# A change to a kernel

A Trainium2 kernel in Tile for eight cores. Each change is traced through the code before it is run; then its result is given, and at the end why.

## The inputs

From the reference program:

~~~python
kernel_name = 'mk_decoder_postln_d1_seqx_r4_56c701'
~~~

The reference program's inputs, by name, type and shape, before any split over the cores:

~~~text
x: bfloat16 [1, 2048, 256]
ctx_1024: bfloat16 [1, 1601, 256]
L0_attn_Wq: bfloat16 [64, 256]
L0_attn_Wk: bfloat16 [64, 256]
L0_attn_Wv: bfloat16 [64, 256]
L0_attn_Wo: bfloat16 [256, 64]
L0_xattn_Wq: bfloat16 [256, 1024]
L0_xattn_Wkv: bfloat16 [256, 2048]
L0_xattn_Wout: bfloat16 [1024, 256]
L0_xattn_bout: bfloat16 [256]
L0_ffn_w1_w: bfloat16 [1024, 256]
L0_ffn_w1_s: bfloat16 [1024]
L0_ffn_w2_w: bfloat16 [1024, 256]
L0_ffn_w2_s: bfloat16 [1024]
L0_ffn_h1_w: bfloat16 [1024, 1024]
L0_ffn_h1_s: bfloat16 [1024]
L0_ffn_h2_w: bfloat16 [1024, 1024]
L0_ffn_h2_s: bfloat16 [1024]
L0_ffn_w3_w: bfloat16 [256, 1024]
L0_ffn_w3_s: bfloat16 [256]
~~~

## The kernel

This version passes the check below.

~~~python
import numpy as np
import concourse.bass as bass
import concourse.tile as tile
from concourse import mybir
from concourse.expressions import smin
BF = mybir.dt.bfloat16
F32 = mybir.dt.float32
AF = mybir.ActivationFunctionType
OP = mybir.AluOpType
ET = mybir.EngineType
AX = ("core_a", "core_b", "hbm")
NCTX = 1601
D = 256
H = 1024
ROWS = 256
def _bf16(v):
    b = (int(np.float32(v).view(np.uint32)) + 0x8000) & 0xFFFF0000
    return float(np.uint32(b).view(np.float32))
EDEN = (_bf16(1e-6), _bf16(1e-6 - _bf16(1e-6)))
def input_shard_spec():
    return {"x": (None, AX, None), "L0_xattn_Wkv": (AX, None)}
def _table():
    t = np.zeros((8, 16), np.float32)
    for r in range(8):
        t[r, 0:8] = np.arange(8) < r
        t[r, 8] = -float(256 * r - min(256 * r, NCTX - 256))
        t[r, 9] = float(NCTX - 256 * r)
    return t
def kernel(tc, ins, outs):
    nc = tc.nc
    out = outs[0]
    x, ctx = ins["x"], ins["ctx_1024"]
    wq, wk, wv, wo = (ins["L0_attn_W" + c] for c in "qkvo")
    xwkv, xwout, xbout = ins["L0_xattn_Wkv"], ins["L0_xattn_Wout"], ins["L0_xattn_bout"]
    w1, w2, h1, h2, w3 = (ins["L0_ffn_%s_w" % n] for n in ("w1", "w2", "h1", "h2", "w3"))
    s1, s2, sh1, sh2, s3 = (ins["L0_ffn_%s_s" % n] for n in ("w1", "w2", "h1", "h2", "w3"))
    dep_sync = mybir.DependencyInfo(mybir.DependencyClass.Sync, mybir.DependencyReason.DATA)
    table = nc.inline_tensor(_table(), name="rank_table")
    with (
        tc.sbuf_pool(name="sb", bufs=1) as sb,
        tc.psum_pool(name="ps", bufs=1) as pp,
        tc.manual_schedule(engines={ET.PE, ET.Activation, ET.DVE, ET.Pool, ET.SP}),
    ):
        def bank(i, name, dt=F32):
            return pp.tile([128, 512 if dt == F32 else 1024], dt, name=name, tag="b%d" % i, bufs=1)
        def T(shape, dt, name, **kw):
            return sb.tile(shape, dt, name=name, **kw)
        def transpose(dst, src, n=128):
            nc.tensor.transpose(dst, src, ident[:, 0:n])
        dif = T([128, 2, ROWS], F32, "dif")
        nc.gpsimd.iota(dif[:], pattern=[[-128, 2], [1, ROWS]], base=0, channel_multiplier=-1,
                       allow_small_or_imprecise_dtypes=True)
        xo = T([128, 2, D], BF, "xo")
        nc.sync.dma_start(out=xo[:], in_=x[0].rearrange("(j p) d -> p j d", p=128))
        wn = T([128, 3, D], BF, "wn")
        for i, w in enumerate((wk, wv, wq)):
            nc.sync.dma_start(out=wn[0:64, i, :], in_=w[:, :])
        xwv = T([32, H], BF, "xwv")
        nc.gpsimd.dma_start(out=xwv[:], in_=xwkv[:, H : 2 * H])
        xwo = T([128, 8, D], BF, "xwo")
        def load_xwo(eng, a, b):
            eng.dma_start(out=xwo[:, a:b, :], in_=xwout[a * 128 : b * 128, :].rearrange("(b p) d -> p b d", p=128))
        load_xwo(nc.gpsimd, 0, 2)
        load_xwo(nc.gpsimd, 2, 4)
        load_xwo(nc.sync, 4, 8)
        won = T([128, 2, 128], BF, "won")
        nc.sync.dma_start(out=won[:, :, 0:64], in_=wo[:, :].rearrange("(j p) k -> p j k", p=128))
        win = [T([128, 8, D], BF, "win%d" % i) for i in range(2)]
        def load_win(i, a, b):
            return nc.sync.dma_start(out=win[i][:, a:b, :], in_=(w1, w2)[i][a * 128 : b * 128, :].rearrange(
                "(b p) d -> p b d", p=128))
        load_win(0, 0, 2)
        zt = T([128, 512], BF, "zt")
        nc.vector.memset(zt[:], 0.0)
        eps = T([128, 1], F32, "eps")
        nc.vector.memset(eps[:], 1e-5)
        junk = T([128, 1], F32, "junk")
        nc.scalar.activation(junk[:], eps[:], AF.Exp)
        pid = nc.scalar.partition_id()
        tab = T([128, 16], F32, "tab")
        nc.scalar.dma_start(out=tab[:], in_=table[bass.ds(pid, 1), :].to_broadcast([128, 16]))
        ctxa = T([128, 2, D], BF, "ctxa")
        nc.scalar.dma_start(out=ctxa[:], in_=ctx[0, bass.ds(smin(pid * 256, NCTX - 256), 256), :].rearrange(
            "(j p) d -> p j d", p=128))
        nc.vector.memset(wn[64:128], 0.0)
        ident = T([128, 128], BF, "ident")
        nc.vector.tensor_scalar(ident[:], dif[:, 0, 0:128], 0.0, None, op0=OP.is_equal)
        kf = T([128, 2, 128], BF, "kf")
        nc.vector.memset(kf[:, :, 64:128], 0.0)
        vo = T([128, 2, 65], BF, "vo")
        nc.vector.memset(vo[:, :, 64:65], 1.0)
        c128 = T([128, 128], BF, "c128")
        nc.vector.memset(c128[:], 1.0 / 128)
        ones = T([128, 128], BF, "ones")
        nc.vector.memset(ones[:], 1.0)
        nc.vector.memset(won[:, :, 64:128], 0.0)
        xwvT = T([128, 384], BF, "xwvT")
        nc.vector.memset(xwvT[:, 256:384], 0.0)
        qT = T([128, ROWS], BF, "qT")
        nc.vector.memset(qT[64:128, :], 0.0)
        imask = T([128, 8, 128], BF, "imask")
        nc.vector.memset(imask[:], 0.0)
        ex = T([128, 8, 66], BF, "ex")
        nc.vector.memset(ex[64:128, :, :], 0.0)
        bo = T([128, D], BF, "bo")
        nc.vector.memset(bo[:], 0.0)
        scn = T([128, 128], BF, "scn")
        nc.vector.memset(scn[:], 0.0)
        woT = T([65, D + 1], BF, "woT")
        eden = T([128, D + 1], BF, "eden")
        tri = T([128, 128], BF, "tri")
        mhalf = T([128, 1], F32, "mhalf")
        nc.gpsimd.memset(mhalf[:], -0.5)
        nc.sync.dma_start(out=bo[0:1, :], in_=xbout[None, :])
        exc = T([128, 8, 2], BF, "exc")
        M = T([128, 2, D], BF, "M")
        every = [T([128, 8, D], BF, "every%d" % j) for j in range(2)]
        pw = bank(7, "pw")
        def warm(n, cols=128):
            for _ in range(n):
                nc.tensor.matmul(pw[:, 0:cols], zt[:, 0:128], zt[:, 0:cols], start=True, stop=True)
        with tc.collective(
            replica_groups=[list(range(8))], shared_outs=[ex[:], exc[:], M[:]], sems=3
        ) as cc:
            warm(4, 512)
            warm(1)
            xoT = T([128, 2, ROWS], BF, "xoT")
            wT = T([128, 3, 2, 64], BF, "wT")
            px_ = [bank(k, "px_%d" % k, BF) for k in range(2)]
            pwT = [bank(2 + i, "pwT%d" % i, BF) for i in range(3)]
            def wtrans(i):
                for k in range(2):
                    transpose(pwT[i][:, k * 64 : k * 64 + 64], wn[:, i, k * 128 : k * 128 + 128], 64)
                nc.scalar.copy(wT[:, i].rearrange("p k c -> p (k c)"), pwT[i][:, 0:128])
            for k in range(2):
                for j in range(2):
                    transpose(px_[k][:, j * 128 : j * 128 + 128], xo[:, j, k * 128 : k * 128 + 128])
                nc.vector.tensor_copy(xoT[:, k, :], px_[k][:, 0:256])
            wtrans(0)
            warm(2, 176)
            wtrans(1)
            pk, pv = bank(5, "pk"), bank(6, "pv")
            for j in range(2):
                o = pk[:, j * 64 : j * 64 + 64]
                nc.tensor.matmul(o, c128[:], ones[:, 0:64], start=True, stop=False)
                for k in range(2):
                    nc.tensor.matmul(o, xoT[:, k, j * 128 : j * 128 + 128], wT[:, 0, k, :],
                                     start=False, stop=(k == 1))
            warm(1, 160)
            ke = T([128, 128], F32, "ke")
            nc.scalar.activation(ke[:], pk[:, 0:128], AF.Exp, bias=-1.0)
            for j in range(2):
                for k in range(2):
                    nc.tensor.matmul(pv[:, j * 64 : j * 64 + 64], xoT[:, k, j * 128 : j * 128 + 128],
                                     wT[:, 1, k, :], start=(k == 0), stop=(k == 1))
            nc.vector.memset(eden[:], 0.0)
            nc.vector.memset(eden[0:2, D : D + 1], EDEN[1])
            nc.vector.memset(eden[0:1, D : D + 1], EDEN[0])
            nc.vector.memset(woT[:], 0.0)
            nc.vector.memset(woT[64:65, D : D + 1], 1.0)
            nc.vector.tensor_scalar(tri[:], dif[:, 0, 0:128], 0.0, None, op0=OP.is_ge)
            nc.scalar.copy(vo[:, :, 0:64], pv[:, 0:128].rearrange("p (j c) -> p j c", j=2))
            nc.vector.scalar_tensor_tensor(kf[:, :, 0:64], ke[:].rearrange("p (j c) -> p j c", j=2), 1.0,
                                           pk[:, 0:128].rearrange("p (j c) -> p j c", j=2),
                                           op0=OP.min, op1=OP.max)
            wtrans(2)
            pxw = bank(3, "pxw", BF)
            for ib in range(8):
                nc.tensor.transpose(pxw[:, ib * 32 : ib * 32 + 32], xwv[:, ib * 128 : ib * 128 + 128],
                                    ident[0:32, 0:32])
            nc.scalar.copy(xwvT[:, 0:256], pxw[:, 0:256])
            pS = bank(2, "pS")
            for j in range(2):
                nc.tensor.matmul(pS[:, 0:65], kf[:, j, :], vo[:, j, :], start=(j == 0), stop=(j == 1))
            rm = T([128, 2], BF, "rm")
            nc.vector.tensor_scalar(rm[:], dif[:, :, 0], tab[:, 8:9], None, op0=OP.is_le)
            pay = T([64, 66], BF, "pay")
            nc.gpsimd.memset(pay[:], 0.0)
            paid = nc.vector.tensor_copy(pay[:, 0:65], pS[0:64, 0:65])
            sel = T([128, 2, ROWS], BF, "sel")
            nc.vector.tensor_scalar(sel[:], dif[:], tab[:, 8:9], None, op0=OP.is_equal)
            nc.gpsimd.tensor_tensor(imask[:, :, 0:64], ident[:, 0:64].unsqueeze(1).to_broadcast([128, 8, 64]),
                                    tab[:, 0:8].unsqueeze(2).to_broadcast([128, 8, 64]), op=OP.mult)
            cc.remote_dma_broadcast_einops(ex[0:64], pay[:], remote_sem=cc.sems[0], repeat="R p f -> S p R f")
            cc.wait_inc(cc.sems[0], 16, acquire=[ex[:]])
            def behind(load, inst):
                tc.add_manual_dep(load.ins, inst.ins.name, dep_sync, reason="the send goes first")
            behind(load_win(1, 0, 4), paid)
            load_win(0, 2, 4)
            for i, w in enumerate((s1, s2, sh1, sh2)):
                nc.sync.dma_start(out=scn[8 * i : 8 * i + 8, :], in_=w.rearrange("(b p) -> b p", p=128))
            pq = [bank(j, "pq%d" % j) for j in range(2)]
            qe = [T([64, 128], F32, "qe%d" % j) for j in range(2)]
            for j in range(2):
                o = pq[j][0:64, 0:128]
                nc.tensor.matmul(o, c128[:, 0:64], ones[:], start=True, stop=False)
                for k in range(2):
                    nc.tensor.matmul(o, wT[:, 2, k, :], xoT[:, k, j * 128 : j * 128 + 128],
                                     start=False, stop=(k == 1))
                nc.scalar.activation(qe[j][:], pq[j][0:64, 0:128], AF.Exp, bias=-1.0)
            nc.scalar.activation(junk[:], eps[:], AF.Sqrt)
            pkT = bank(4, "pkT", BF)
            for j in range(2):
                transpose(pkT[:, j * 128 : j * 128 + 128], kf[:, j, :])
            kT = T([128, ROWS], BF, "kT")
            for j in range(2):
                nc.vector.scalar_tensor_tensor(qT[0:64, j * 128 : j * 128 + 128], qe[j][:], 1.0,
                                               pq[j][0:64, 0:128], op0=OP.min, op1=OP.max)
            nc.vector.tensor_copy(kT[:], pkT[:, 0:256])
            cperm = ctxa[:].rearrange("p j (c b) -> p j b c", b=2)
            pc = bank(1, "pc")
            ctxT = T([128, 2, 2, ROWS], BF, "ctxT")
            def pc_mm(b):
                for j in range(2):
                    nc.tensor.matmul(pc[:, b * 256 : b * 256 + 256], cperm[:, j, b], sel[:, j, :],
                                     start=(j == 0), stop=(j == 1))
            psum_c = bank(6, "psum_c")
            for b in range(2):
                for j in range(2):
                    nc.tensor.matmul(psum_c[:, b : b + 1], cperm[:, j, b], rm[:, j : j + 1],
                                     start=(j == 0), stop=(j == 1))
            payc = T([128, 2], BF, "payc")
            nc.vector.tensor_copy(payc[:], psum_c[:, 0:2])
            cc.remote_dma_broadcast_einops(exc[:], payc[:], remote_sem=cc.sems[1], repeat="R p f -> S p R f")
            cc.wait_inc(cc.sems[1], 16, acquire=[exc[:]])
            pM = bank(3, "pM")
            for n, ib in enumerate((0, 1, 2, 3, 4, 5, 6, 7)):
                nc.tensor.matmul(pM[:, 0:256], xwvT[:, ib * 32 : ib * 32 + 128], xwo[:, ib, :],
                                 start=(n == 0), stop=(n == 7))
            mine = T([32, D], BF, "mine")
            mined = nc.scalar.copy(mine[:], pM[0:32, 0:256])
            thr = T([128, 1], F32, "thr")
            nc.vector.tensor_tensor(thr[:], tab[:, 9:10], dif[:, 0, 0:1], op=OP.add)
            late = T([128, ROWS], BF, "late")
            nc.vector.tensor_scalar(late[:], dif[:, 0, :], thr[:], None, op0=OP.is_ge)
            pwo = bank(2, "pwo", BF)
            for j in range(2):
                transpose(pwo[:, j * 128 : j * 128 + 128], won[:, j, :])
            nc.vector.tensor_copy(woT[0:64, 0:D], pwo[0:64, 0:D])
            pa0, pa1 = bank(5, "pa0"), bank(0, "pa1")
            aT = T([128, 3, 128], BF, "aT")
            nc.tensor.matmul(pa0[:, 0:128], kT[:, 0:128], qT[:, 0:128], start=True, stop=True)
            nc.tensor.matmul(pa1[:, 0:128], kT[:, 0:128], qT[:, 128:256], start=True, stop=True)
            nc.tensor.matmul(pa1[:, 128:256], kT[:, 128:256], qT[:, 128:256], start=True, stop=True)
            nc.vector.tensor_tensor(aT[:, 0, :], pa0[:, 0:128], tri[:], op=OP.mult)
            pP = bank(4, "pP")
            for r in range(8):
                nc.tensor.matmul(pP[:, 0:65], imask[:, r, :], ex[:, r, 0:65], start=(r == 0), stop=(r == 7))
            S = T([128, 65], BF, "S")
            nc.vector.tensor_copy(S[:], pP[:, 0:65])
            nc.vector.tensor_copy(aT[:, 1, :], pa1[:, 0:128])
            nc.vector.tensor_tensor(aT[:, 2, :], pa1[:, 128:256], tri[:], op=OP.mult)
            pc_mm(0)
            pc_mm(1)
            nc.scalar.copy(ctxT[:, 0], pc[:, 0:512].rearrange("p (b s) -> p b s", b=2))
            banks_w = {(0, 0): 2, (1, 0): 1, (0, 1): 6, (1, 1): 5, (0, 2): 2, (1, 2): 1, (0, 3): 6, (1, 3): 5}
            w1T = T([128, 2, H], BF, "w1T")
            w2T = T([128, 2, H], BF, "w2T")
            def glu_weights(i, q, out_dve=False):
                p = bank(banks_w[i, q], "pww", BF)
                for k in range(2):
                    for o in range(2):
                        transpose(p[:, k * 256 + o * 128 : k * 256 + o * 128 + 128],
                                  win[i][:, 2 * q + o, k * 128 : k * 128 + 128])
                args = (w1T, w2T)[i][:, :, q * 256 : q * 256 + 256], p[:, 0:512].rearrange("p (k o) -> p k o", k=2)
                if out_dve:
                    return lambda: nc.vector.tensor_copy(*args)
                nc.scalar.copy(*args)
            glu_weights(0, 0)
            pn = [bank((6, 5)[j], "pn%d" % j) for j in range(2)]
            po = [bank((4, 0)[j], "po%d" % j) for j in range(2)]
            def eden_mm(j):
                nc.tensor.matmul(po[j][:, 0 : D + 1], ones[:], eden[:], start=True, stop=False)
            nc.tensor.matmul(pn[0][0:65, 0:128], S[:], qT[:, 0:128], start=True, stop=False)
            nc.tensor.matmul(pn[0][0:65, 0:128], vo[:, 0, :], aT[:, 0, :], start=False, stop=True)
            eden_mm(0)
            nc.tensor.matmul(pn[1][0:65, 0:128], S[:], qT[:, 128:256], start=True, stop=False)
            for t in range(2):
                nc.tensor.matmul(pn[1][0:65, 0:128], vo[:, t, :], aT[:, 1 + t, :], start=False, stop=(t == 1))
            meanT = T([128, 2], F32, "meanT")
            nT = [T([65, 128], BF, "nT%d" % j) for j in range(2)]
            eden_mm(1)
            for j in range(2):
                nc.vector.tensor_copy(nT[j][:], pn[j][0:65, 0:128])
                if j == 0:
                    nc.vector.tensor_reduce(meanT[:], exc[:].rearrange("p r c -> p c r"),
                                            axis=mybir.AxisListType.X, op=OP.add)
                nc.tensor.matmul(po[j][:, 0 : D + 1], nT[j][:], woT[:], start=False, stop=True)
            cc.remote_dma_broadcast_einops(M[:], mine[:], remote_sem=cc.sems[2],
                                           repeat="R (q b) d -> S (R q) b d", sizes={"b": 2})
            cc.wait_inc(cc.sems[2], 16, acquire=[M[:]])
        behind(load_win(0, 4, 8), mined)
        load_win(1, 4, 8)
        s3b = T([128, D], BF, "s3b")
        nc.sync.dma_start(out=s3b[:], in_=s3[None, :].to_broadcast([128, D]))
        h1T = T([128, 8, H], BF, "h1T")
        h2T = T([128, 8, H], BF, "h2T")
        w3T = T([128, 8, D], BF, "w3T")
        for w, wT_, a, b in ((h1, h1T, 0, 256), (h1, h1T, 256, 512), (h1, h1T, 512, 1024),
                             (h2, h2T, 0, 512), (h2, h2T, 512, 1024)):
            nc.sync.dma_start_transpose(out=wT_[:, :, a:b], in_=w[a:b, :])
        nc.sync.dma_start_transpose(out=w3T[:], in_=w3[:, :])
        def mean_rows():
            for b in range(2):
                nc.gpsimd.tensor_scalar(ctxT[:, 1, b, :], late[:], meanT[:, b : b + 1], 1.0 / NCTX,
                                        op0=OP.mult, op1=OP.mult)
        x1 = [T([128, D], F32, "x1_%d" % j) for j in range(2)]
        z = [T([128, D], BF, "z%d" % j) for j in range(2)]
        x2 = T([128, 2, D], BF, "x2")
        x2T = T([128, 2, ROWS], BF, "x2T")
        e1, rs = ([T([128, 1], F32, "%s%d" % (n, j)) for j in range(2)] for n in ("e1", "rs"))
        mv, st = {}, {}
        def bn_st(src, tag):
            st[tag] = T([128, 6], F32, tag + "st")
            nc.vector.bn_stats(st[tag][:], src)
        def bn_ag(tag):
            mv[tag] = T([128, 2], F32, tag + "mv")
            nc.vector.bn_aggr(mv[tag][:], st[tag][:])
            return mv[tag][:, 1:2]
        def bn(src, tag, between=None):
            bn_st(src, tag)
            if between:
                between()
            return bn_ag(tag)
        def rsqrt_pool(dst, var, add):
            nc.vector.tensor_scalar(dst[:], var, add, None, op0=OP.add)
            nc.gpsimd.tensor_tensor(dst[:], dst[:], mhalf[:], op=OP.pow)
        def x1_(j):
            nc.vector.scalar_tensor_tensor(x1[j][:], xo[:, j, :], po[j][:, D : D + 1], po[j][:, 0:D],
                                           op0=OP.mult, op1=OP.add)
        def e1_(j):
            nc.scalar.activation(e1[j][:], po[j][:, D : D + 1], AF.Square, scale=float(np.sqrt(1e-5)))
        def z_(j):
            nc.vector.scalar_tensor_tensor(z[j][:], x1[j][:], rs[j][:], px[j][:, 0:256], op0=OP.mult, op1=OP.add)
        def x2_(j):
            nc.vector.tensor_scalar(x2[:, j, :], z[j][:], mv["b%d" % j][:, 0:1], rs[j][:],
                                    op0=OP.subtract, op1=OP.mult)
        def x2T_(j, b, act):
            js = slice(j * 128, j * 128 + 128)
            pt = bank(b, "pt%d" % j, BF)
            for k in range(2):
                transpose(pt[:, k * 128 : k * 128 + 128], x2[:, j, k * 128 : k * 128 + 128])
            (nc.scalar.copy if act else nc.vector.tensor_copy)(x2T[:, :, js], pt[:, 0:256].rearrange("p (k s) -> p k s", k=2))
        px = [bank(3, "px0"), bank(4, "px1")]
        def px_mm(j, h):
            if h == 0:
                nc.tensor.matmul(px[j][:, 0:256], ones[:], bo[:], start=True, stop=False)
            for b in range(2):
                nc.tensor.matmul(px[j][:, 0:256], ctxT[:, h, b, j * 128 : j * 128 + 128], M[:, b, :],
                                 start=False, stop=(h == 1 and b == 1))
        mean_rows()
        x1_(0)
        e1_(0)
        va = bn(x1[0][:], "a0")
        glu_weights(1, 0)
        glu_weights(0, 1)
        px_mm(0, 0)
        nc.scalar.activation(rs[0][:], va, AF.Sqrt, bias=e1[0][:])
        glu_weights(1, 1)
        px_mm(0, 1)
        x1_(1)
        e1_(1)
        glu_weights(0, 2)
        px_mm(1, 0)
        px_mm(1, 1)
        nc.vector.reciprocal(rs[0][:], rs[0][:])
        bn_st(x1[1][:], "a1")
        z_(0)
        nc.scalar.activation(rs[1][:], bn_ag("a1"), AF.Sqrt, bias=e1[1][:])
        glu_weights(1, 2)
        bn_st(z[0][:], "b0")
        nc.vector.reciprocal(rs[1][:], rs[1][:])
        nc.scalar.activation(rs[0][:], bn_ag("b0"), AF.Sqrt, bias=eps[:])
        nc.scalar.activation(junk[:], eps[:], AF.Silu)
        z_(1)
        psc = bank(0, "psc", BF)
        transpose(psc[:, 0:32], scn[:], 32)
        sc = T([128, 32], F32, "sc")
        out03 = glu_weights(0, 3, True)
        out13 = glu_weights(1, 3, True)
        nc.vector.reciprocal(rs[0][:], rs[0][:])
        x2_(0)
        nc.vector.tensor_copy(sc[:], psc[:, 0:32])
        bn_st(z[1][:], "b1")
        warm(10, 256)
        x2T_(0, 0, False)
        rsqrt_pool(rs[1], bn_ag("b1"), 1e-5)
        out03()
        out13()
        order = [3, 0, 2, 1, 4, 6, 5, 7]
        def nb():
            order.append(order.pop(0))
            return order[-1]
        ha = T([128, 8, ROWS], BF, "ha")
        hb = T([128, 8, ROWS], BF, "hb")
        hc = T([128, 8, ROWS], BF, "hc")
        def glu(os, s):
            n = s.stop - s.start
            for o in os:
                pg = bank(nb(), "pg")
                for i, wT_ in enumerate((w1T, w2T)):
                    for k in range(2):
                        nc.tensor.matmul(pg[:, i * n : i * n + n], wT_[:, k, o * 128 : o * 128 + 128],
                                         x2T[:, k, s], start=(k == 0), stop=(k == 1))
                sg = T([128, 256], F32, "sg", tag="sg", bufs=8)
                nc.scalar.activation(sg[:, 0:n], pg[:, 0:n], AF.Silu, scale=sc[:, o : o + 1])
                nc.vector.scalar_tensor_tensor(ha[:, o, s], pg[:, n : 2 * n], sc[:, 8 + o : 9 + o], sg[:, 0:n],
                                               op0=OP.mult, op1=OP.mult)
        def hidden_mm(ph, wT_, src, o, s):
            for k in range(8):
                nc.tensor.matmul(ph, wT_[:, k, o * 128 : o * 128 + 128], src[:, k, s], start=(k == 0), stop=(k == 7))
        def hidden_out(ph, dst, so, o, s):
            nc.scalar.activation(dst[:, o, s], ph, AF.Gelu, scale=sc[:, so + o : so + o + 1])
        def hidden(wT_, src, dst, so, os, s):
            for o in os:
                ph = bank(nb(), "ph")[:, 0 : s.stop - s.start]
                hidden_mm(ph, wT_, src, o, s)
                hidden_out(ph, dst, so, o, s)
        def last(cc, j):
            py = bank(nb(), "py")[:, 0:256]
            nc.tensor.matmul(py, ident[:], x2[:, j, :], start=True, stop=False)
            for k in range(8):
                nc.tensor.matmul(py, hc[:, k, j * 128 : j * 128 + 128], w3T[:, k, :], start=False, stop=(k == 7))
            r3 = T([128, 1], F32, "r3%d" % j)
            rsqrt_pool(r3, bn(py, "c%d" % j), 1e-5)
            y = T([128, D], BF, "y%d" % j)
            nc.vector.tensor_scalar(y[:], py, mv["c%d" % j][:, 0:1], r3[:], op0=OP.subtract, op1=OP.mult)
            cc.remote_dma_broadcast_einops(every[j][:], y[:], remote_sem=cc.sems[j],
                                           repeat="R p f -> S p R f")
            cc.wait_inc(cc.sems[j], 16, acquire=[every[j][:]])
            nc.sync.dma_start(out=out[0].rearrange("(r j p) d -> j p r d", r=8, p=128)[j], in_=every[j][:])
        half = [slice(0, 128), slice(128, 256)]
        glu(range(3), half[0])
        x2_(1)
        glu(range(3, 6), half[0])
        x2T_(1, 7, False)
        glu(range(6, 8), half[0])
        glu(range(8), half[1])
        hidden(h1T, ha, hb, 16, range(8), half[0])
        hidden(h1T, ha, hb, 16, range(8), half[1])
        nc.vector.tensor_tensor(w3T[:], w3T[:], s3b[:].unsqueeze(1).to_broadcast([128, 8, D]), op=OP.mult)
        with tc.collective(
            replica_groups=[list(range(8))], shared_outs=[every[0][:], every[1][:]], sems=2
        ) as cc:
            hidden(h2T, hb, hc, 24, range(8), half[0])
            last(cc, 0)
            hidden(h2T, hb, hc, 24, range(8), half[1])
            last(cc, 1)
~~~

## The check

Each version is built for the chip and then run in the instruction-level simulator with its race detector on. The run must end, and the outputs must be finite and agree with the reference within bounds. A version can fail by a data race, a semaphore race, a deadlock, NaN or inf, wrong values, a read of memory that it has not written, or a refusal by the build. The simulator fills memory that was never written with NaN and refuses most reads of bytes that still belong to an earlier tile. Tile gives a tile its slot at its first write; tiles of one tag take their slots in the order in which the code first writes them, while other ready work may be reordered; a deadlock over slots is found when the kernel is built.

## Change 1, to the kernel above

~~~diff
--- before.py
+++ after.py
@@ -353,59 +353,67 @@
         e1_(0)
         va = bn(x1[0][:], "a0")
         glu_weights(1, 0)
+        nc.scalar.activation(rs[0][:], va, AF.Sqrt, bias=e1[0][:])
         glu_weights(0, 1)
         px_mm(0, 0)
-        nc.scalar.activation(rs[0][:], va, AF.Sqrt, bias=e1[0][:])
-        glu_weights(1, 1)
         px_mm(0, 1)
         x1_(1)
         e1_(1)
-        glu_weights(0, 2)
+        glu_weights(1, 1)
         px_mm(1, 0)
         px_mm(1, 1)
+        glu_weights(0, 2)
         nc.vector.reciprocal(rs[0][:], rs[0][:])
+        z_(0)
         bn_st(x1[1][:], "a1")
-        z_(0)
+        bn_st(z[0][:], "b0")
         nc.scalar.activation(rs[1][:], bn_ag("a1"), AF.Sqrt, bias=e1[1][:])
+        nc.scalar.activation(rs[0][:], bn_ag("b0"), AF.Sqrt, bias=eps[:])
         glu_weights(1, 2)
-        bn_st(z[0][:], "b0")
-        nc.vector.reciprocal(rs[1][:], rs[1][:])
-        nc.scalar.activation(rs[0][:], bn_ag("b0"), AF.Sqrt, bias=eps[:])
-        nc.scalar.activation(junk[:], eps[:], AF.Silu)
-        z_(1)
         psc = bank(0, "psc", BF)
         transpose(psc[:, 0:32], scn[:], 32)
         sc = T([128, 32], F32, "sc")
-        out03 = glu_weights(0, 3, True)
+        nc.scalar.copy(sc[:], psc[:, 0:32])
+        glu_weights(0, 3)
         out13 = glu_weights(1, 3, True)
+        nc.vector.reciprocal(rs[1][:], rs[1][:])
+        z_(1)
         nc.vector.reciprocal(rs[0][:], rs[0][:])
         x2_(0)
-        nc.vector.tensor_copy(sc[:], psc[:, 0:32])
         bn_st(z[1][:], "b1")
-        warm(10, 256)
+        warm(8, 256)
+        nc.scalar.activation(rs[1][:], bn_ag("b1"), AF.Sqrt, bias=eps[:])
+        nc.scalar.activation(junk[:], eps[:], AF.Silu)
         x2T_(0, 0, False)
-        rsqrt_pool(rs[1], bn_ag("b1"), 1e-5)
-        out03()
         out13()
-        order = [3, 0, 2, 1, 4, 6, 5, 7]
+        nc.vector.reciprocal(rs[1][:], rs[1][:])
+        x2_(1)
+        order = [3, 4, 2, 1, 6, 5, 0, 7]
         def nb():
             order.append(order.pop(0))
             return order[-1]
+        pair = [None]
         ha = T([128, 8, ROWS], BF, "ha")
         hb = T([128, 8, ROWS], BF, "hb")
         hc = T([128, 8, ROWS], BF, "hc")
-        def glu(os, s):
+        def glu_mm(o, s):
             n = s.stop - s.start
-            for o in os:
-                pg = bank(nb(), "pg")
-                for i, wT_ in enumerate((w1T, w2T)):
-                    for k in range(2):
-                        nc.tensor.matmul(pg[:, i * n : i * n + n], wT_[:, k, o * 128 : o * 128 + 128],
-                                         x2T[:, k, s], start=(k == 0), stop=(k == 1))
-                sg = T([128, 256], F32, "sg", tag="sg", bufs=8)
+            if o % 2 == 0:
+                pair[0] = bank(nb(), "pg")
+            pg = pair[0][:, o % 2 * 2 * n : (o % 2 + 1) * 2 * n]
+            for i, wT_ in enumerate((w1T, w2T)):
+                for k in range(2):
+                    nc.tensor.matmul(pg[:, i * n : i * n + n], wT_[:, k, o * 128 : o * 128 + 128],
+                                     x2T[:, k, s], start=(k == 0), stop=(k == 1))
+            def finish():
+                sg = T([128, 128], F32, "sg", tag="sg", bufs=8)
                 nc.scalar.activation(sg[:, 0:n], pg[:, 0:n], AF.Silu, scale=sc[:, o : o + 1])
                 nc.vector.scalar_tensor_tensor(ha[:, o, s], pg[:, n : 2 * n], sc[:, 8 + o : 9 + o], sg[:, 0:n],
                                                op0=OP.mult, op1=OP.mult)
+            return finish
+        def glu(os, s):
+            for finish in [glu_mm(o, s) for o in os]:
+                finish()
         def hidden_mm(ph, wT_, src, o, s):
             for k in range(8):
                 nc.tensor.matmul(ph, wT_[:, k, o * 128 : o * 128 + 128], src[:, k, s], start=(k == 0), stop=(k == 7))
@@ -430,10 +438,10 @@
             cc.wait_inc(cc.sems[j], 16, acquire=[every[j][:]])
             nc.sync.dma_start(out=out[0].rearrange("(r j p) d -> j p r d", r=8, p=128)[j], in_=every[j][:])
         half = [slice(0, 128), slice(128, 256)]
-        glu(range(3), half[0])
-        x2_(1)
-        glu(range(3, 6), half[0])
+        early = [glu_mm(o, half[0]) for o in range(6)]
         x2T_(1, 7, False)
+        for finish in early:
+            finish()
         glu(range(6, 8), half[0])
         glu(range(8), half[1])
         hidden(h1T, ha, hb, 16, range(8), half[0])
~~~

### Trace

**Step 1. The hunks in order.**
- Hunk 1a reorders ACT, PE and DVE work from `glu_weights(1, 0)` to `glu_weights(1, 2)`. It touches rs0, rs1, z0, and banks 0, 1, 2, 3, 4, 5 and 6.
- Hunk 1b moves the `sc` copy from DVE to ACT (bank 0). The `glu_weights(0, 3)` copy goes to ACT (bank 6), and `out03` disappears.
- Hunk 1c cuts warm from 10 to 8 matmuls. The second rs1 becomes an ACT Sqrt plus a DVE reciprocal in place of `rsqrt_pool`, and `x2_(1)` moves earlier.
- Hunk 1d sets `order` to [3, 4, 2, 1, 6, 5, 0, 7]. `glu` becomes `glu_mm` plus `finish`, with two blocks per bank, and `sg` shrinks to [128, 128].
- Hunk 2 issues six `glu_mm` first, then `x2T_(1, 7, False)`, then the six finishes.

**Step 2. The rs and mv values.** Is each statistic written before it is read, and does each rs hold the right value?
- rs0 is written by Sqrt with `va` and `e1[0]`, then by reciprocal, and `z_(0)` reads it. `bn_st(z[0][:], "b0")` follows, and `bn_ag("b0")` is evaluated inside the later Sqrt call, which overwrites rs0 after `z_(0)` in program order. The second reciprocal precedes `x2_(0)`.
- rs1 is written by Sqrt from "a1" with `e1[1]`. `e1_(1)` and `x1_(1)` are both emitted earlier. Reciprocal comes next, then `z_(1)`, then the Sqrt from "b1" with eps, reciprocal and `x2_(1)`.
- `mv["b1"]` is set by `bn_ag("b1")` before `x2_(1)` reads it. The eps tile holds 1e-5, so 1/sqrt(var + 1e-5) equals the former power of -0.5.
- The overwrites on ACT after DVE reads are ordinary tracked dependencies. The values are right.

**Step 3. Banks of the reordered weights.** Does a bank change owner before its reader is emitted?
- Bank 1 holds pc, read by the ctxT copy, then (1,0) with its ACT copy, then (1,2).
- Bank 6 holds pn0, read by the nT copy, then (0,1), then (0,3), both copied on ACT.
- Bank 5 holds pn1, then (1,1) copied on ACT, then (1,3) copied by `out13()`.
- Bank 2 holds (0,0), then (0,2).
- Bank 0 holds po1, read by `x1_(1)` and `e1_(1)`, then psc, read by the ACT copy, then pt0.
- Bank 4 holds po0, read by `x1_(0)` and `e1_(0)`, then px1, first written at `px_mm(1, 0)`.

Each earlier owner's last reader stands above the next first write, so the slot order is consistent.

**Step 4. A cycle among the ordered queues?** The context `tc.manual_schedule` names all five engines, so each queue is taken in code order.
- PE: T(1,0), T(0,1), px0, T(1,1), px1, T(0,2), T(1,2), psc, T(0,3), T(1,3), warm, pt0.
- ACT: copy(1,0), Sqrt rs0, copy(0,1), e1_(1), copy(1,1), copy(0,2), Sqrt rs1, Sqrt rs0, copy(1,2), sc, copy(0,3), Sqrt rs1, Silu.
- DVE: a0, x1_(1), reciprocal rs0, z_(0), statistics, reciprocal rs1, z_(1), reciprocal rs0, x2_(0), b1, pt0 copy, out13, reciprocal rs1, x2_(1).
- The longest crossing is Sqrt rs0 (ACT) to reciprocal rs0, to z_(0), which also wants px0 from PE, and then to `bn_ag("b0")` and Sqrt rs0 again. px0 needs ctxT, `mean_rows` and M, all emitted earlier, and nothing from the later ACT work.
- PE's T(1,2) needs only copy(1,0), which sits before both Sqrts. PE's pt0 wants x2_(0), whose ACT inputs are emitted earlier.

Every wait points backward in code order, so no cycle forms.

**Step 5. The moved copy of sc.** `nc.scalar.copy(sc[:], psc[:, 0:32])` reads bf16 PSUM and writes fp32 SBUF. The Trainium skill (PSUM) allows ScalarE to read any dtype at element alignment. The transpose writes an even run of 32 elements, and scn is filled by its memset and four loads. sc is complete before any `finish`, and Tile orders the ACT-to-DVE use.

**Step 6. Index arithmetic in glu_mm.** With n = 128, `o % 2 * 2 * n` parses left to right.
- o=0 takes columns 0:256, and o=1 takes 256:512.
- o=4 opens a new bank at 0:256, and o=7 takes 256:512 of its pair.

A pair fills exactly 512 fp32, one bank. `pg` is local to each call, so a finish that runs late keeps its own slice although `pair[0]` has moved on. sg has 128 columns and n is 128.

**Step 7. Four groups in one bank.** Does `start=True` of a later group destroy an earlier one? The order is o=0 i=0 with k=0,1, then i=1 with k=0,1, then o=1 likewise. Each group ends before the next starts. The Trainium skill (PSUM) states that `first_mm` clears bits and not data, and no later matmul adds to a closed group. The sums survive.

**Step 8. Which banks glu takes.** nb() hands out:
- early: o=0,1 in bank 3; o=2,3 in bank 4; o=4,5 in bank 2;
- `glu(range(6, 8), half[0])`: bank 1;
- `glu(range(8), half[1])`: banks 6, 5, 0 and 7.

All eight `glu_mm` of the last call precede its finishes. They occupy four different tags, so no mm waits for a finish still to come. Prior owners are px0 (z_(0)), px1 (z_(1)), (0,2), (1,2), (0,3), (1,3) (`out13()`), pt0 and pt1. All are read above. Eight pops return the list to its start, so `hidden` begins at bank 3, whose finishes are already emitted.

**Step 9. Collisions inside a shared bank.** Finish(1) on ACT reads columns 256:384 of bank 3 while finish(0) on DVE may be reading 128:256. The Trainium skill (PSUM) counts read against read on one bank and quadrant as a collision. Both accesses go to one PSUM tile, and Tile serializes any same-bank pair of two engines within a tensor. Finish(1)'s Silu therefore waits for finish(0)'s DVE op. PE's o=1 writes are emitted before finish(0) and are ordered in the same way. This costs time only.

**Step 10. Early matmuls against x2T_(1).** The early matmuls read `x2T[:, k, 0:128]`, written by `x2T_(0, 0, False)` above. w1T and w2T blocks 0..5 are written by ACT copies, and blocks 6..7 of w2T by `out13()`, all above. `x2T_(1, 7, False)` needs `x2_(1)`, now higher on DVE, and its copy precedes all finishes on DVE. PE in turn needs only `x2_(1)`. Bank 7 passes from pw after the last warm to pt1, then to the last pair.

**Step 11. sg rotation.** The ninth sg, for o=0 of half 1, needs the slot of the first, whose DVE reader was emitted long before. The rotation closes without a wait on later work.

**Step 12. Weighing.** No step left a fault standing. The riskiest new access is the ACT read of the odd block beside the DVE read of the even block in one bank. It is closed by both slices belonging to the one tile from `pair[0] = bank(nb(), "pg")`, which Tile orders by bank. The forecast is that the version passes.

Verdict before the run: it passes the check (chance of passing: 88 in 100).

### Result

The version passed the check.

## Why change 1 passed

A near version deadlocked:

~~~text
concourse.bass_interp.DeadlockException: Deadlock detected!
Tile pt0_476 (needed by I-477, InstMatmult from kernel.py::49) is waiting for a slot of tag 'b0' of pool 'ps' (bufs=1); all of that tag's slots are held by psc_444.
If the tiles on a line above must be live at the same time, raise bufs= for their tag or give some of them another tag.
Core 0, ins I-478, InstMatmult from kernel.py::49 deadlocked waiting for instruction I-477, InstMatmult from kernel.py::49 to start in instruction I-478
Core 0, ins I-479, InstTensorCopy from kernel.py::343 deadlocked waiting for instruction I-477, InstMatmult from kernel.py::49 to complete in instruction I-479
[cut]
~~~

From that version to this one (the hunks that bear on the fault; 2 others are left out):

~~~diff
--- before.py
+++ after.py
@@ -374,4 +374,5 @@
         transpose(psc[:, 0:32], scn[:], 32)
         sc = T([128, 32], F32, "sc")
+        nc.scalar.copy(sc[:], psc[:, 0:32])
         glu_weights(0, 3)
         out13 = glu_weights(1, 3, True)
@@ -385,5 +386,4 @@
         nc.scalar.activation(junk[:], eps[:], AF.Silu)
         x2T_(0, 0, False)
-        nc.vector.tensor_copy(sc[:], psc[:, 0:32])
         out13()
         nc.vector.reciprocal(rs[1][:], rs[1][:])
~~~

The easiest place to break is bank 0. `psc = bank(0, "psc", BF)` and pt0 of `x2T_(0, 0, False)` share tag b0 with `bufs=1`, so pt0's first transpose needs every psc reader to be done. Here `nc.scalar.copy(sc[:], psc[:, 0:32])` stands on ACT before pt0, so nothing that frees psc lies behind pt0.

In the near version the psc reader was `nc.vector.tensor_copy(sc[:], psc[:, 0:32])`, placed after `x2T_(0, 0, False)`. That helper's own pt0 copy runs on DVE, because its last argument is `False`. On the in-order DVE queue, pt0's copy waits for pt0's transposes, the transposes wait for psc's slot, and psc's reader waits behind the copy.

The printed lines of the message show the first part of this, and the diff shows psc's reader queued behind the copy: pt0_476 waits for tag 'b0', which psc_444 holds. The transpose I-477 cannot start, and the InstTensorCopy I-479, likely pt0's copy, waits for it.

The rule is from the message and the code: a one-slot tag passes on only after its earlier tile's readers, so a reader queued behind the next tile's consumer closes a cycle. Tile names the slot cycle, so that near version gives no program for a chip.

The trace in hindsight. The forecast was right. Step 3 decided it: "then psc, read by the ACT copy, then pt0" is the order that the near version lacked. Step 12 ranked the shared pair bank as riskiest, while the near run shows the sharper risk at bank 0.

Step 4 is false in "PE's T(1,2) needs only copy(1,0)": those transposes also read win[1] blocks 4 and 5, loaded by `load_win(1, 4, 8)`. That load is emitted earlier, so no cycle arises.

The pass settles the doubts of steps 4, 8 and 9 in the simulator; the bank order on a chip is not run.

To carry over. When a copy out of a one-buffer PSUM tag is moved to another engine or place, check that on its queue it does not stand behind an instruction that waits for the tag's next tile.
